# A change to a kernel

A Trainium2 kernel in Tile for eight cores. Each change is traced through the code before it is run; then its result is given, and at the end why.

## The inputs

From the reference program:

~~~python
kernel_name = 'mk_seq_postln_d1_jaxref_r4_66ff6c'
~~~

The reference program's inputs, by name, type and shape, before any split over the cores:

~~~text
L0_attn_hidden_states: bfloat16 [1, 2048, 512]
L0_attn_w_qa: bfloat16 [384, 512]
L0_attn_q_a_ln_w: bfloat16 [384]
L0_attn_w_qb: bfloat16 [3072, 384]
L0_attn_w_kva: bfloat16 [192, 512]
L0_attn_kv_a_ln_w: bfloat16 [128]
L0_attn_w_kvb: bfloat16 [4096, 128]
L0_attn_w_o: bfloat16 [512, 2048]
L0_ffn_weight: bfloat16 [512, 512]
L0_ffn_scale_weight: bfloat16 [512]
L0_ffn_bias: bfloat16 [512]
~~~

## The kernel

This version passes the check below.

~~~python
import numpy as np
import concourse.bass as bass
from concourse import mybir
from concourse.libnrt import PhysicalAddress
from concourse.replica_groups import get_dma_mask_from_physical, logical_to_physical_core_id
F32 = mybir.dt.float32
BF16 = mybir.dt.bfloat16
ACT = mybir.ActivationFunctionType
ALU = mybir.AluOpType
AX = mybir.AxisListType
GROUPS = [list(range(8))]
def input_shard_spec():
    return {}
def _tables():
    import ml_dtypes
    inv_freq = 1.0 / 10000.0 ** (np.arange(0, 64, 2, dtype=np.float32) / 64)
    t = np.arange(2048, dtype=np.float32)
    fr = np.outer(t, inv_freq.astype(np.float32)).astype(np.float32)
    cos, sin = np.cos(fr), np.sin(fr)
    qtab = np.zeros((8, 2, 128, 256), np.float32)
    for i in range(8):
        rows = np.arange(256) * 8 + i
        c, s = cos[rows].T, sin[rows].T
        qtab[i] = np.concatenate([c, c, c, c], axis=0), np.concatenate([s, s, s, s], axis=0)
    r, k = np.arange(128)[:, None] // 16, np.arange(128)[:, None] % 16
    j = np.arange(16)[None, :]
    mask = np.stack([(k < j) | ((k == j) & (r <= i)) for i in range(8)]).astype(np.float32)
    turn = np.zeros((128, 128), np.float32)
    e = np.arange(32)
    for src, dst, sign in ((0, 0, 1), (3, 0, -1), (1, 1, 1), (2, 1, 1), (1, 2, 1), (2, 2, 1), (3, 3, 1), (0, 3, -1)):
        turn[32 * src + e, 32 * dst + e] = sign
    cmn = np.concatenate([np.eye(128), turn], axis=1).astype(ml_dtypes.bfloat16)
    rank = np.broadcast_to(np.arange(8, dtype=np.float32)[:, None, None], (8, 128, 16))
    percore = np.concatenate([mask, rank, qtab[:, 0], qtab[:, 1]], axis=2).astype(ml_dtypes.bfloat16)
    return cmn, percore
def kernel(tc, ins, outs):
    nc = tc.nc
    cmn_np, percore_np = _tables()
    cmn_d = nc.inline_tensor(cmn_np, name="cmntab")
    percore_d = nc.inline_tensor(percore_np, name="coretab")
    x = ins["L0_attn_hidden_states"]
    w_qa, w_qb = ins["L0_attn_w_qa"], ins["L0_attn_w_qb"]
    w_kva, w_kvb, w_o = ins["L0_attn_w_kva"], ins["L0_attn_w_kvb"], ins["L0_attn_w_o"]
    q_ln, kv_ln = ins["L0_attn_q_a_ln_w"], ins["L0_attn_kv_a_ln_w"]
    f_w, f_s, f_b = ins["L0_ffn_weight"], ins["L0_ffn_scale_weight"], ins["L0_ffn_bias"]
    out = outs[0]
    FULL = 4096
    NOK = 8
    LMIN, LMAX = 2.0 ** -60, 2.0 ** 60
    SCALE = 192.0 ** -0.5
    with (
        tc.tile_pool(name="cst", bufs=1) as cst,
        tc.tile_pool(name="wrk", bufs=2) as wrk,
        tc.tile_pool(name="wr1", bufs=1) as wr1,
        tc.tile_pool(name="pp", bufs=3) as pp,
        tc.psum_pool(name="psS", bufs=4) as psS,
        tc.tile_pool(name="pp1", bufs=5) as pp1,
        tc.psum_pool(name="psO", bufs=1) as psO,
        tc.psum_pool(name="psM", bufs=1) as psM,
    ):
        wkva = wr1.tile([128, 2, 512], BF16, name="far")
        cmn = cst.tile([128, 256], BF16, name="cmn")
        ident, turn_m = cmn[:, 0:128], cmn[:, 128:256]
        xq = cst.tile([128, 2, 512], BF16, name="xq")
        wqa = cst.tile([128, 3, 512], BF16, name="wqa")
        ctab = cst.tile([128, 544], BF16, name="ctab")
        mk, rank_col, qcos, qsin = ctab[:, 0:16], ctab[:, 16:17], ctab[:, 32:288], ctab[:, 288:544]
        kvln = cst.tile([128, 1], BF16, name="kvln")
        qln = cst.tile([128, 3], BF16, name="qln")
        wqbn = cst.tile([128, 2, 384], BF16, name="wqbn")
        wqbp = cst.tile([128, 8, 384], BF16, name="wqbp")
        wkb = cst.tile([128, 2, 128], BF16, name="wkb")
        wvl = cst.tile([128, 2, 128], BF16, name="wvl")
        wol = cst.tile([128, 4, 256], BF16, name="wol")
        fw = cst.tile([64, 512], BF16, name="fw")
        fs = cst.tile([64, 1], BF16, name="fs")
        share = cst.tile([128, 1344], BF16, name="share")
        wovl = share[:, 0:1024].rearrange("p (h d) -> p h d", h=2)
        fpay = share[:, 1024:1344].rearrange("p (k o) -> p k o", k=5)
        eps6 = cst.tile([128, 1], F32, name="eps6")
        eps5 = cst.tile([128, 1], F32, name="eps5")
        ones = cst.tile([128, 128], BF16, name="ones")
        warm = cst.tile([128, 512], BF16, name="warm")
        pid = nc.partition_id()
        nc.scalar.dma_start(out=cmn[:], in_=cmn_d[:, :])
        nc.scalar.dma_start(out=wkva[:, 0, :], in_=w_kva[0:128, :])
        nc.scalar.dma_start(out=wkva[0:64, 1, :], in_=w_kva[128:192, :])
        nc.gpsimd.dma_start(out=kvln[:], in_=kv_ln[:].rearrange("(j p) -> p j", p=128))
        nc.gpsimd.dma_start(out=qln[:], in_=q_ln[:].rearrange("(j p) -> p j", p=128))
        xrow = x[0]
        xint = xrow.rearrange("(b p i) d -> i p b d", b=2, p=128, i=8)
        first = nc.sync.dma_start(out=xq[:], in_=xint[bass.ds(pid, 1)].squeeze(0))
        nc.scalar.preload_act_table_set("natural_log_exp_and_others")
        nc.vector.memset(ones[:], 1.0)
        nc.vector.memset(warm[:], 0.0)
        nc.vector.memset(eps6[:], 1e-6)
        zf = cst.tile([128, 1024], BF16, name="zf")
        zfin = cst.tile([128, 8, 512], BF16, name="zfin")
        fl = cst.tile([1, 2], BF16, name="fl")
        flall = cst.tile([1, 8, 2], BF16, name="flall")
        cnt = cst.tile([1, 9], F32, name="cnt")
        nc.vector.memset(fl[:], 0.0)
        nc.vector.memset(fpay[:, 4, :], 0.0)
        nc.gpsimd.memset(zfin[:], 0.0)
        nc.vector.memset(eps5[:], 1e-5)
        wqbe = w_qb[:, :].rearrange("(p e r) q -> e r p q", e=2, r=192)
        wqbi = w_qb[:, :].rearrange("(h i r) q -> i r h q", i=8, r=192)[bass.ds(pid, 1)].squeeze(0)
        wkvbi = w_kvb[:, :].rearrange("(i h r) q -> i r h q", i=8, h=2, r=256)[bass.ds(pid, 1)].squeeze(0)
        wkbi = w_kvb[:, :].rearrange("(h i r) q -> i r h q", i=8, h=2, r=256)[bass.ds(pid, 1)].squeeze(0)
        def load_pe(eng, g):
            ps = slice(2 * g, 2 * g + 4)
            for e in range(2):
                eng.dma_start(out=wqbp[64 * e:64 * e + 64, ps, :], in_=wqbe[e, 128:192, ps, :])
        with tc.issue_after(first.ins):
            nc.sync.dma_start(out=wqbn[:], in_=wqbi[0:128])
            nc.sync.dma_start(out=wkb[:], in_=wkbi[0:128])
            nc.sync.dma_start(out=wqa[:], in_=w_qa[:, :].rearrange("(j p) d -> p j d", p=128))
            nc.sync.dma_start(out=ctab[:], in_=percore_d[bass.ds(pid, 1)].squeeze(0))
            load_pe(nc.sync, 0)
        wt = psS.tile([128, 512], F32, name="S")
        for _ in range(8):
            nc.tensor.matmul(wt[:], lhsT=ones[:], rhs=warm[:], start=True, stop=True)
        def transpose_x(src, name):
            dst = cst.tile([128, 4, 256], BF16, name=name)
            for half in range(2):
                ps = psS.tile([128, 2, 256], BF16, name="S")
                for k in range(2):
                    for b in range(2):
                        c = 2 * half + k
                        nc.tensor.transpose(ps[:, k, b * 128:(b + 1) * 128], src[:, b, c * 128:(c + 1) * 128], ident)
                if half:
                    nc.scalar.copy(dst[:, 2:4], ps[:])
                else:
                    nc.vector.tensor_copy(dst[:, 0:2], ps[:])
            return dst
        wkvaT = cst.tile([128, 4, 192], BF16, name="wkvaT")
        ps = psO.tile([128, 4, 192], BF16, name="oA")
        for k in range(4):
            nc.tensor.transpose(ps[:, k, 0:128], wkva[:, 0, k * 128:(k + 1) * 128], ident)
            nc.tensor.transpose(ps[:, k, 128:192], wkva[0:64, 1, k * 128:(k + 1) * 128], ident[0:64, 0:64])
        nc.vector.tensor_copy(wkvaT[:], ps[:])
        xqT = transpose_x(xq, "xqT")
        wcl = cst.tile([128, 2, 3, 128], BF16, name="wcl")
        for h in range(2):
            ps = psM.tile([128, 3, 128], F32, name="my"[h])
            for j in range(3):
                nc.tensor.matmul(ps[:, j, :], lhsT=wqbn[:, h, j * 128:(j + 1) * 128], rhs=wkb[:, h, :], start=True,
                                 stop=True)
            (nc.vector.tensor_copy if h else nc.scalar.copy)(wcl[:, h], ps[:])
        wqaT = cst.tile([128, 4, 384], BF16, name="wqaT")
        for j in range(3):
            ps = psS.tile([128, 4, 128], BF16, name="S")
            for k in range(4):
                nc.tensor.transpose(ps[:, k, :], wqa[:, j, k * 128:(k + 1) * 128], ident)
            (nc.scalar.copy if j == 1 else nc.vector.tensor_copy)(wqaT[:, :, j * 128:(j + 1) * 128], ps[:])
        lat = psO.tile([128, 256], F32, name="oB")
        kpe = psO.tile([64, 256], F32, name="oA")
        for k in range(4):
            nc.tensor.matmul(lat[:], lhsT=wkvaT[:, k, 0:128], rhs=xqT[:, k, :], start=(k == 0), stop=(k == 3))
        for k in range(4):
            nc.tensor.matmul(kpe[:], lhsT=wkvaT[:, k, 128:192], rhs=xqT[:, k, :], start=(k == 0), stop=(k == 3))
        sqk = wr1.tile([128, 256], BF16, name="sqk")
        nc.scalar.activation(sqk[:], lat[:], ACT.Square)
        ssk = psM.tile([128, 256], F32, name="m")
        pay = cst.tile([128, 512], BF16, name="pay")
        kcs = wr1.tile([128, 256], BF16, name="kcs")
        nc.vector.tensor_mul(kcs[0:64], kpe[:], qcos[0:64])
        nc.vector.tensor_mul(kcs[64:128], kpe[:], qsin[0:64])
        sq = wr1.tile([128, 3, 256], BF16, name="sq")
        cqr = cst.tile([128, 3, 256], BF16, name="cqr")
        for j in range(3):
            cq = psS.tile([128, 256], F32, name="S")
            for k in range(4):
                nc.tensor.matmul(cq[:], lhsT=wqaT[:, k, j * 128:(j + 1) * 128], rhs=xqT[:, k, :],
                                 start=(k == 0), stop=(k == 3))
            nc.scalar.activation(sq[:, j], cq[:], ACT.Square)
            nc.vector.tensor_scalar_mul(cqr[:, j, :], cq[:], qln[:, j:j + 1])
            if j == 0:
                nc.tensor.matmul(ssk[:], lhsT=ones[:], rhs=sqk[:], start=True, stop=True)
                rk = wr1.tile([128, 256], F32, name="rk")
                nc.scalar.activation(rk[:], ssk[:], ACT.Ln, bias=eps6[:], scale=1.0 / 128)
                nc.scalar.activation(rk[:], rk[:], ACT.Exp, scale=-0.5)
            elif j == 1:
                kro = psM.tile([128, 256], F32, name="m")
                nc.tensor.matmul(kro[:], lhsT=turn_m, rhs=kcs[:], start=True, stop=True)
                nc.vector.scalar_tensor_tensor(pay[:, 0:256], lat[:], kvln[:], rk[:], ALU.mult, ALU.mult)
        nc.scalar.copy(pay[:, 256:512], kro[:])
        wp = cst.tile([128, 3, 8, 128], BF16, name="wp")
        turn = [0]
        def bank(shape, dt, hot):
            turn[0] += 1
            names = ("m", "y") if not hot else ("m", "S", "y", "S")
            n = names[turn[0] % len(names)]
            return (psS if n == "S" else psM).tile(shape, dt, name=n)
        def proj_wp(g, hot):
            pt = bank([128, 2, 3, 128], BF16, hot)
            for p in range(2):
                for j in range(3):
                    nc.tensor.transpose(pt[:, p, j], wqbp[:, 2 * g + p, j * 128:(j + 1) * 128], ident)
            (nc.scalar.copy if hot and g else nc.vector.tensor_copy)(wp[:, :, 2 * g:2 * g + 2, :].rearrange("c j p d -> c p j d"), pt[:])
        for g in range(2):
            proj_wp(g, True)
        ssq = psO.tile([128, 256], F32, name="oB")
        for j in range(3):
            nc.tensor.matmul(ssq[:], lhsT=ones[:], rhs=sq[:, j, :], start=(j == 0), stop=(j == 2))
        rq = wr1.tile([128, 256], F32, name="rq")
        nc.scalar.activation(rq[:], ssq[:], ACT.Ln, bias=eps6[:], scale=1.0 / 384)
        nc.scalar.activation(rq[:], rq[:], ACT.Exp, scale=-0.5)
        cqn = cst.tile([128, 3, 256], BF16, name="cqn")
        for j in range(3):
            nc.vector.tensor_mul(cqn[:, j, :], cqr[:, j, :], rq[:])
        nc.vector.tensor_mul(qcos, qcos, rq[:])
        nc.vector.tensor_mul(qsin, qsin, rq[:])
        kvall = wr1.tile([128, 8, 512], BF16, name="Sx")
        keys = cst.tile([128, 2, 16, 128], BF16, name="keys")
        vall = cst.tile([128, 16, 128], BF16, name="vall")
        last_dve = [None]
        def gather_keys(g):
            for rot in range(2):
                src = kvall[:, :, 256 * rot + 64 * g:256 * rot + 64 * g + 64].rearrange("p r (b k) -> p b r k", b=4)
                last_dve[0] = nc.vector.tensor_copy(keys[:, rot, 4 * g:4 * g + 4, :].rearrange("p b (r k) -> p b r k", r=8), src)
        def make_v(g):
            ps = psM.tile([128, 4, 128], BF16, name="my"[g % 2])
            for b in range(4):
                nc.tensor.transpose(ps[:, b, :], keys[:, 0, 4 * g + b, :], ident)
            nc.vector.tensor_copy(vall[:, 4 * g:4 * g + 4, :], ps[:])
        wc = cst.tile([128, 16, 3, 128], BF16, name="wc")
        wcr = wc[:].rearrange("p (h r) j d -> p h r (j d)", h=2)
        wclr = wcl[:].rearrange("p h j d -> p h (j d)")
        with tc.collective(replica_groups=GROUPS, shared_outs=[kvall[:], wc[:]], sems=3) as cc:
            inc0 = cc.remote_dma_broadcast_einops(wcr[:, 0], wclr[:, 0], remote_sem=cc.sems[0], repeat="R p f -> S p R f")
            inc1 = cc.remote_dma_broadcast_einops(kvall[:], pay[:], remote_sem=cc.sems[1], repeat="R p f -> S p R f")
            inc2 = cc.remote_dma_broadcast_einops(wcr[:, 1], wclr[:, 1], remote_sem=cc.sems[2], repeat="R p f -> S p R f")
            with tc.issue_after(cc.last_trigger.ins):
                load_pe(nc.gpsimd, 2)
                nc.gpsimd.dma_start(out=wvl[:], in_=wkvbi[128:256])
                nc.gpsimd.dma_start(
                    out=wol[:],
                    in_=w_o[:, :].rearrange("(t p) (i c) -> i p t c", p=128, i=8)[bass.ds(pid, 1)].squeeze(0),
                )
                mine = f_w[:, :].rearrange("(i o) d -> i o d", i=8)[bass.ds(pid, 1)].squeeze(0)
                nc.gpsimd.dma_start(out=fw[:], in_=mine)
                nc.gpsimd.dma_start(out=fs[:], in_=f_s[:].rearrange("(i o u) -> i o u", i=8, u=1)[bass.ds(pid, 1)].squeeze(0))
                nc.gpsimd.dma_start(out=fpay[1:2, 4, :], in_=f_b[:].rearrange("(i o) -> i o", i=8)[bass.ds(pid, 1)])
            cc.wait_inc(cc.sems[0], inc0, acquire=[wcr[:, 0]])
            cc.wait_inc(cc.sems[1], inc1, acquire=[kvall[:]])
            cc.wait_inc(cc.sems[2], inc2, acquire=[wcr[:, 1]])
        qn = cst.tile([128, 16, 256], BF16, name="qn")
        qp = cst.tile([128, 8, 2, 256], BF16, name="qp")
        qpv = qp[:].rearrange("d p e q -> d (p e) q")
        def proj_qp(g, hot):
            pe = bank([128, 2, 256], F32, hot)
            for p in range(2):
                for j in range(3):
                    nc.tensor.matmul(pe[:, p], lhsT=wp[:, j, 2 * g + p, :], rhs=cqr[:, j, :], start=(j == 0),
                                     stop=(j == 2))
            qe = wrk.tile([128, 2, 256], BF16, name="qe")
            nc.scalar.copy(qe[:], pe[:])
            with tc.issue_after(last_dve[0].ins):
              for e in range(2):
                for d, tab in ((0, qcos), (1, qsin)):
                    nc.vector.tensor_mul(qp[64 * d:64 * d + 64, 2 * g:2 * g + 2, e, :], qe[64 * e:64 * e + 64],
                                         tab[64 * e:64 * e + 64].unsqueeze(1).broadcast_to([64, 2, 256]))
        def proj_qn(h, hot):
            pq = bank([128, 2, 256], F32, hot)
            for e in range(2):
                for j in range(3):
                    nc.tensor.matmul(pq[:, e, :], lhsT=wc[:, h + e, j, :], rhs=cqn[:, j, :], start=(j == 0),
                                     stop=(j == 2))
            (nc.vector.tensor_copy if (h // 2) % 2 and not hot else nc.scalar.copy)(qn[:, h:h + 2, :], pq[:])
        gather_keys(0)
        for g in range(2):
            proj_qp(g, True)
        for h in range(0, 8, 2):
            proj_qn(h, True)
        woT = wr1.tile([128, 2, 512], BF16, name="Pn")
        shared = cst.tile([128, 8, 1344], BF16, name="shared")
        wov = shared[:, :, 0:1024].rearrange("p r (h d) -> p r h d", h=2)
        fwT = shared[:, :, 1024:1344].rearrange("p r (k o) -> p k r o", k=5)
        fws = wr1.tile([64, 512], BF16, name="far")
        fsum = cst.tile([64, 1], F32, name="fsum")
        fsb = cst.tile([64, 1], BF16, name="fsb")
        def wo_t(h):
            ps = bank([128, 512], BF16, False)
            for t in range(4):
                nc.tensor.transpose(ps[:, t * 128:(t + 1) * 128], wol[:, t, h * 128:(h + 1) * 128], ident)
            nc.vector.tensor_copy(woT[:, h, :], ps[:])
        def wov_mm(h):
            ps = bank([128, 512], F32, False)
            nc.tensor.matmul(ps[:], lhsT=wvl[:, h, :], rhs=woT[:, h, :], start=True, stop=True)
            nc.vector.tensor_copy(wovl[:, h, :], ps[:])
        def ffn_t():
            nc.vector.tensor_scalar(fws[:], fw[:], fs[:], 0.0, ALU.mult, ALU.add, accum_out=fsum[:])
            nc.vector.tensor_copy(fsb[:], fsum[:])
            ps = bank([128, 4, 64], BF16, False)
            for k in range(4):
                nc.tensor.transpose(ps[:, k, :], fws[:, k * 128:(k + 1) * 128], ident[0:64, 0:64])
            nc.vector.tensor_copy(fpay[:, 0:4, :], ps[:])
            ps = bank([1, 64], F32, False)
            nc.tensor.matmul(ps[:], lhsT=fsb[:], rhs=ident[0:64, 0:64], start=True, stop=True)
            nc.vector.tensor_copy(fpay[0:1, 4, :], ps[:])
        def share_weights():
            with tc.collective(replica_groups=GROUPS, shared_outs=[shared[:]], sems=1) as cc:
                (recv,) = cc.sems
                inc = cc.remote_dma_broadcast_einops(shared[:], share[:], remote_sem=recv, repeat="R p f -> S p R f")
                cc.wait_inc(recv, inc, acquire=[shared[:]])
        fill = []
        for g in (2, 3):
            fill.append([lambda g=g: proj_wp(g, False)])
            fill.append([lambda g=g: proj_qp(g, False)])
            fill.append([lambda h=4 * g: proj_qn(h, False)])
            fill.append([lambda h=4 * g + 2: proj_qn(h, False)])
        fill.append([lambda: wo_t(0), lambda: wo_t(1)])
        fill.append([lambda: wov_mm(0), lambda: wov_mm(1)])
        fill.append([ffn_t, share_weights])
        acc_t, o_t, oT_t, y_t = {}, {}, {}, {}
        last_mm = [None]
        held = []
        def emit_scores(u):
            pair, quads, kb, t0, t1 = u
            n = len(quads)
            q0 = max(t0, 16 * (kb - 8 * pair))
            qs = slice(128 * pair + q0, 128 * pair + t1)
            if u[:2] == (1, (0, 1)) and kb in (1, 5, 9):
                gather_keys((kb + 3) // 4)
            KT, KP = keys[:, 0, kb, :], keys[:, 1, kb, :]
            Ss = [psS.tile([128, 4, 128], F32, name="S") for _ in quads]
            for S, qd in zip(Ss, quads):
                nc.tensor.matmul(S[:, :, q0:t1], lhsT=KT, rhs=qn[:, 4 * qd:4 * qd + 4, qs], start=True, stop=False)
            for S, qd in zip(Ss, quads):
                last_mm[0] = nc.tensor.matmul(S[:, :, q0:t1], lhsT=KP, rhs=qpv[:, 4 * qd:4 * qd + 4, qs], start=False, stop=True)
            P = (pp if n == 2 else pp1).tile([128, n, 4, 128], BF16, name="P%d" % n)
            for i, S in enumerate(Ss):
                nc.scalar.activation(P[:, i, :, q0:t1], S[:, :, q0:t1], ACT.Exp, scale=SCALE)
            if kb >= 8 * pair:
                Pd = P[:, :, :, q0:q0 + 16].rearrange("p g h q -> p (g h) q")
                nc.vector.tensor_mul(Pd, Pd, mk.unsqueeze(1).broadcast_to([128, 4 * n, 16]))
            return P
        def emit_pv(u, P):
            pair, quads, kb, t0, t1 = u
            n = len(quads)
            q0 = max(t0, 16 * (kb - 8 * pair))
            nkb = 8 * pair + 8
            final = quads == (3,) and pair == 1
            end = kb == 7 if final else kb == nkb - 1
            if u[:2] == (1, (0, 1)) and kb % 4 == 0:
                make_v(kb // 4)
            V = vall[:, kb, :]
            if kb == 0:
                acc_t[u[:2]] = wrk.tile([128, n, 4, 128], BF16, name="acc%d%d" % (n, pair))
                for qd in quads:
                    o_t[pair, qd] = psO.tile([128, 4, 128], F32, name="oB" if pair == 0 or qd == 1 else "oA")
            acc = acc_t[u[:2]]
            if kb == 0:
                last_dve[0] = nc.vector.tensor_copy(acc[:], P[:])
            else:
                last_dve[0] = nc.vector.tensor_add(acc[:, :, :, q0:t1], acc[:, :, :, q0:t1], P[:, :, :, q0:t1])
            for i, qd in enumerate(quads):
                nc.tensor.matmul(o_t[pair, qd][:, :, q0:t1], lhsT=V, rhs=P[:, i, :, q0:t1], start=(kb == 0),
                                 stop=end, skip_group_check=True)
            if end:
                for i, qd in enumerate(quads):
                    held.append(finish_quad(pair, qd, acc[:, i], slice(t0, t1)))
                if not final or t1 == 128:
                    for scale, _ in held:
                        scale()
                    if final:
                        o_proj(1, range(12, 16), last=True)
                        with tc.issue_after(last_mm[0].ins):
                            for _, count in held:
                                count()
                    else:
                        for _, count in held:
                            count()
                    held.clear()
        def o_proj(pair, heads, first=False, last=False, again=False):
            oT = oT_t[pair]
            if pair == 1 and not again:
                if first:
                    y_t[pair] = [psM.tile([128, 256], F32, name="y"), psO.tile([128, 256], F32, name="oB")]
                for c, yh in enumerate(y_t[pair]):
                    cs = slice(256 * c, 256 * c + 256)
                    if first:
                        nc.tensor.matmul(yh[:], lhsT=ident, rhs=xq[:, pair, cs], start=True, stop=False)
                    for h in heads:
                        last_mm[0] = nc.tensor.matmul(yh[:], lhsT=oT[:, h, :], rhs=wov[:, h // 2, h % 2, cs], start=False,
                                                      stop=(last and h == heads[-1]))
                return
            if first:
                y_t[pair] = psM.tile([128, 512], F32, name="m" if again else "y")
                nc.tensor.matmul(y_t[pair][:], lhsT=ident, rhs=xq[:, pair, :], start=True, stop=False)
            for h in heads:
                nc.tensor.matmul(y_t[pair][:], lhsT=oT[:, h, :], rhs=wov[:, h // 2, h % 2, :], start=False,
                                 stop=(last and h == heads[-1]))
        def keep_warm(n, pool=None):
            wt = psS.tile([128, 512], F32, name="S") if pool is None else psO.tile([128, 512], F32, name="oA")
            for _ in range(n):
                nc.tensor.matmul(wt[:], lhsT=ones[:], rhs=warm[:], start=True, stop=True)
        def finish_quad(pair, qd, acc, toks):
            if qd == 0:
                oT_t[pair] = wrk.tile([128, 16, 128], BF16, name="oT")
            oT = oT_t[pair]
            tail = pair == 1 and qd == 3
            ob = o_t[pair, qd]
            if not tail:
                ob = wrk.tile([128, 4, 128], F32, name="ob")
                (nc.vector.tensor_copy if qd % 2 else nc.scalar.copy)(ob[:], o_t[pair, qd][:])
            late = toks.start > 0
            n = toks.stop - toks.start
            lp = psS.tile([128, 4, n], F32, name="S") if tail else psM.tile([128, 4, n], F32, name="m")
            mm = nc.tensor.matmul(lp[:], lhsT=ones[:], rhs=acc[:, :, toks], start=True, stop=True)
            if late:
                with tc.issue_after(mm.ins):
                    keep_warm(8)
            lc = wrk.tile([128, 4, n], F32, name="lc%d" % n)
            ri = wrk.tile([128, 4, n], F32, name="ri%d" % n)
            nc.vector.tensor_scalar(lc[:], lp[:], LMIN, LMAX, ALU.max, ALU.min)
            nc.scalar.activation(ri[:], lc[:], ACT.Ln)
            nc.scalar.activation(ri[:], ri[:], ACT.Exp, scale=-1.0)
            def scale():
                nc.vector.tensor_mul(oT[:, 4 * qd:4 * qd + 4, toks], ob[:, :, toks], ri[:])
            def count():
                bad = wr1.tile([1, 4, n], F32, name="bad%d" % n)
                slot = 8 if late else 4 * pair + qd
                nc.vector.scalar_tensor_tensor(bad[:], lp[0:1], 1.0, lc[0:1], ALU.mult, ALU.is_equal,
                                               accum_out=cnt[:, slot:slot + 1])
            return scale, count
        def exact_attention(pair, oT):
            nk = 1024 * (pair + 1)
            far = wr1.tile([128, 1024], F32, name="far")
            nc.gpsimd.iota(far[:], pattern=[[1, 1024]], base=0, channel_multiplier=-8,
                           allow_small_or_imprecise_dtypes=True)
            rank_f = wrk.tile([128, 1], F32, name="rank_f")
            nc.vector.tensor_copy(rank_f[:], rank_col)
            nc.vector.tensor_scalar(far[:], far[:], rank_f[:], -3.0e38, ALU.is_gt, ALU.mult)
            for h in range(16):
                qs = slice(128 * pair, 128 * pair + 128)
                Sx = wr1.tile([128, 2048], F32, name="Sx")
                for c in range(2 * pair + 2):
                    S = psS.tile([128, 512], F32, name="S")
                    for rot, q in ((0, qn), (1, qpv)):
                        ks = keys[:, rot, 4 * c:4 * c + 4, :].rearrange("p b (r k) -> p b k r", r=8)
                        nc.tensor.matmul(S[:], lhsT=q[:, h, qs], rhs=ks, start=(rot == 0), stop=(rot == 1))
                    dst = Sx[:, 512 * c:512 * c + 512]
                    if c >= 2 * pair:
                        nc.vector.tensor_add(dst, S[:], far[:, 512 * (c - 2 * pair):512 * (c - 2 * pair) + 512])
                    else:
                        nc.vector.tensor_copy(dst, S[:])
                m = wrk.tile([128, 1], F32, name="mx")
                nc.vector.reduce_max(out=m[:], in_=Sx[:, 0:nk], axis=AX.X)
                nc.vector.tensor_scalar_sub(Sx[:, 0:nk], Sx[:, 0:nk], m[:])
                l = wrk.tile([128, 1], F32, name="lx")
                nc.scalar.activation(Sx[:, 0:nk], Sx[:, 0:nk], ACT.Exp, scale=SCALE, accum_out=l[:])
                nc.vector.reciprocal(l[:], l[:])
                Pn = wr1.tile([128, 2048], BF16, name="Pn")
                nc.vector.tensor_scalar_mul(Pn[:, 0:nk].rearrange("p (b r k) -> p b k r", r=8, k=16),
                                            Sx[:, 0:nk].rearrange("p (b k r) -> p b k r", r=8, k=16), l[:])
                o = psS.tile([128, 4, 128], F32, name="S")
                for c in range(nk // 512):
                    tp = psM.tile([128, 4, 128], BF16, name="m")
                    for b in range(4):
                        nc.tensor.transpose(tp[:, b, :], Pn[:, 512 * c + 128 * b:512 * c + 128 * b + 128], ident)
                    PT = wrk.tile([128, 4, 128], BF16, name="PT")
                    nc.vector.tensor_copy(PT[:], tp[:])
                    for b in range(4):
                        kb = 4 * c + b
                        nc.tensor.matmul(o[:, 0, :], lhsT=vall[:, kb, :],
                                         rhs=PT[:, b, :], start=(kb == 0), stop=(kb == nk // 128 - 1))
                nc.vector.tensor_copy(oT[:, h, :], o[:, 0, :])
        def stats(ys):
            n = len(ys)
            st = wrk.tile([128, n, 6], F32, name="bnst%d" % n)
            mv = wrk.tile([128, 2], F32, name="bnmv")
            for i in range(n):
                nc.vector.bn_stats(st[:, i, :], ys[i])
            nc.vector.bn_aggr(mv[:], st[:])
            return mv
        zs = [slice(512, 1024), slice(0, 512)]
        def rest(pair, again=False, tail=False):
            if tail:
                zp = [psM.tile([128, 256], F32, name="m"), psS.tile([128, 256], F32, name="S")]
                ys = [t[:] for t in y_t[pair]]
            else:
                zp = [psS.tile([128, 512], F32, name="S") if again else psM.tile([128, 512], F32, name="m")]
                ys = [y_t[pair][:]]
            w = 512 // len(zp)
            cs = [slice(w * i, w * i + w) for i in range(len(zp))]
            rcs = [slice(w // 64 * i, w // 64 * i + w // 64) for i in range(len(zp))]
            if tail:
                with tc.issue_after(last_mm[0].ins):
                    keep_warm(2, psO)
            yb = wrk.tile([128, 512], BF16, name="x1")
            for y, c in zip(ys, cs):
                nc.scalar.copy(yb[:, c], y)
            x1T = wrk.tile([128, 4, 128], BF16, name="x1T")
            mv = stats(ys)
            for half in range(2):
                ps = (psM if again or not tail else psS).tile([128, 2, 128], BF16, name="S" if tail else "y")
                for k in range(2):
                    nc.tensor.transpose(ps[:, k, :], yb[:, (2 * half + k) * 128:(2 * half + k + 1) * 128], ident)
                (nc.scalar.copy if half == 0 else nc.vector.tensor_copy)(x1T[:, 2 * half:2 * half + 2, :], ps[:])
            for z, c in zip(zp, cs):
                nc.tensor.matmul(z[:], lhsT=ident, rhs=yb[:, c], start=True, stop=False)
            ms = wrk.tile([128, 2], BF16, name="ms")
            e2 = wrk.tile([128, 1], F32, name="e2")
            lv = wrk.tile([128, 1], F32, name="lv")
            nc.vector.tensor_scalar_mul(ms[:, 0:1], mv[:, 0:1], -1.0)
            nc.scalar.activation(lv[:], mv[:, 1:2], ACT.Ln, bias=eps5[:])
            nc.scalar.activation(ms[:, 1:2], lv[:], ACT.Exp, scale=0.5)
            nc.vector.tensor_scalar(e2[:], mv[:, 1:2], 1e-5, 1e-5, ALU.add, ALU.mult)
            mp = psS.tile([2, 128], BF16, name="S") if tail else psM.tile([2, 128], BF16, name="y")
            nc.tensor.transpose(mp[:], ms[:], ident)
            mT = wrk.tile([2, 128], BF16, name="mT")
            nc.vector.tensor_copy(mT[:], mp[:])
            for z, rc in zip(zp, rcs):
                for k in range(4):
                    nc.tensor.matmul(z[:], lhsT=x1T[:, k, :], rhs=fwT[:, k, rc], start=False, stop=False)
                nc.tensor.matmul(z[:], lhsT=mT[:], rhs=fwT[0:2, 4, rc], start=False, stop=True)
            o = zf[:, zs[pair]]
            zv = stats([z[:] for z in zp])
            rs = wrk.tile([128, 1], F32, name="bnrs")
            nc.scalar.activation(rs[:], zv[:, 1:2], ACT.Ln, bias=e2[:])
            nc.scalar.activation(rs[:], rs[:], ACT.Exp, scale=-0.5)
            if tail:
                nb = wrk.tile([128, 1], F32, name="bnnb")
                nc.vector.scalar_tensor_tensor(nb[:], zv[:, 0:1], -1.0, rs[:], ALU.mult, ALU.mult)
                nc.scalar.activation(o[:, 0:256], zp[0][:], ACT.Identity, bias=nb[:], scale=rs[:])
                nc.vector.tensor_scalar(o[:, 256:512], zp[1][:], zv[:, 0:1], rs[:], ALU.subtract, ALU.mult)
            else:
                nc.vector.tensor_scalar(o, zp[0][:], zv[:, 0:1], rs[:], ALU.subtract, ALU.mult)
        def deliver_first():
            zall = wr1.tile([128, 8, 512], BF16, name="Sx")
            with tc.collective(replica_groups=GROUPS, shared_outs=[zall[:]], sems=1) as cc:
                (recv,) = cc.sems
                inc = cc.remote_dma_broadcast_einops(zall[:], zf[:, zs[0]], remote_sem=recv, repeat="R p f -> S p R f")
                cc.wait_inc(recv, inc, acquire=[zall[:]])
            nc.sync.dma_start(out=outp[0], in_=zall[:])
        def share_flags():
            good_f = wrk.tile([1, 1], F32, name="good_f")
            nc.vector.reduce_sum(out=good_f[:], in_=cnt[:], axis=AX.X)
            nc.vector.tensor_single_scalar(fl[:, 0:1], good_f[:], float(FULL), op=ALU.is_equal)
            with tc.collective(replica_groups=GROUPS, shared_outs=[flall[:]], sems=1) as cc:
                (recv,) = cc.sems
                inc = cc.remote_dma_broadcast_einops(flall[:], fl[:], remote_sem=recv, repeat="R p f -> S p R f")
                cc.wait_inc(recv, inc, acquire=[flall[:]])
            h4 = wrk.tile([1, 4, 2], F32, name="h4")
            nc.gpsimd.tensor_add(h4[:], flall[:, 0:4], flall[:, 4:8])
            h2 = wrk.tile([1, 2, 2], F32, name="h2")
            nc.gpsimd.tensor_add(h2[:], h4[:, 0:2], h4[:, 2:4])
            h1 = wrk.tile([1, 2], F32, name="h1")
            nc.gpsimd.tensor_add(h1[:], h2[:, 0], h2[:, 1])
            good = wrk.tile([1, 2], mybir.dt.int32, name="good")
            nc.gpsimd.tensor_copy(good[:], h1[:])
            return good
        def deliver_last(good):
            rv = nc.values_load(good[0:1, 0:1], min_val=0, max_val=8)
            with tc.If(rv < NOK, preferred_fallthrough_block=False):
                for pair in range(2):
                    exact_attention(pair, oT_t[pair])
                    o_proj(pair, range(16), first=True, last=True, again=True)
                    rest(pair, again=True)
                deliver_first()
            with tc.collective(replica_groups=GROUPS, shared_outs=[zfin[:]], sems=4) as cc:
                for arm in tc.SwitchCoreId([mybir.EngineType.Pool], n=128):
                    rank = arm.logical % 8
                    root = PhysicalAddress.from_phys(logical_to_physical_core_id(arm.logical - rank))
                    if rank:
                        for ps, sem in zip(halves, cc.sems):
                            cc.remote_dma(zfin[ps, rank, :], zf[ps, zs[1]], remote_sem=sem, pid=root.pnc,
                                          routing_id=root.rid,
                                          dma_engine_mask=get_dma_mask_from_physical(arm.pa.phys, root.phys))
                    else:
                        cc.wait_entry_barrier(synchronizes=[zfin[:]])
                        n = 0
                        for r in range(1, 8):
                            peer = logical_to_physical_core_id(arm.logical + r)
                            n += bin(get_dma_mask_from_physical(peer, root.phys)).count("1")
                        for ps, sem in zip(halves, cc.sems):
                            cc.wait_inc(sem, n, acquire=[zfin[ps]])
            nc.sync.dma_start(out=outp[1][:, 0, :], in_=zf[:, zs[1]])
            for ps in halves:
                nc.sync.dma_start(out=outp[1][ps, 1:8], in_=zfin[ps, 1:8])
        halves = [slice(32 * i, 32 * i + 32) for i in range(4)]
        outp = out[0].rearrange("(b p i) d -> b p i d", b=2, p=128, i=8)
        units = [(1, (0, 1), kb, 0, 128) for kb in range(16)]
        short = [(0, (qd,), kb, 0, 128) for qd in range(4) for kb in range(8)]
        for kb in range(16):
            units += [(1, (2,), kb, 0, 128)] + short[2 * kb:2 * kb + 2]
        p3 = len(units)
        order = [0, 1, 2, 3, 4, 8, 9, 10, 11, 12, 13, 14, 15]
        units += [(1, (3,), kb, 0, 128) for kb in order]
        units += [(1, (3,), kb, t0, t1) for t0, t1 in ((0, 64), (64, 128)) for kb in (5, 6, 7)]
        after = {
            1: lambda: o_proj(0, range(8), first=True),
            2: lambda: o_proj(0, range(8, 16), last=True),
            3: lambda: (rest(0), deliver_first()),
            7: lambda: o_proj(1, range(6), first=True),
            10: lambda: o_proj(1, range(6, 12)),
        }
        pending = []
        for i, u in enumerate(units):
            pending.append((u, emit_scores(u)))
            while sum(len(v[1]) for v, _ in pending) > 2:
                emit_pv(*pending.pop(0))
            if i < 16 and u[2] >= 4:
                with tc.issue_after(last_mm[0].ins), tc.issue_after(last_dve[0].ins):
                    for _ in range(2):
                        for f in (fill.pop(0) if fill else ()):
                            f()
            if i - p3 in after:
                after[i - p3]()
        for v in pending:
            emit_pv(*v)
        good = share_flags()
        rest(1, tail=True)
        deliver_last(good)
~~~

## The check

Each version is built for the chip and then run in the instruction-level simulator with its race detector on. The run must end, and the outputs must be finite and agree with the reference within bounds. A version can fail by a data race, a semaphore race, a deadlock, NaN or inf, wrong values, a read of memory that it has not written, or a refusal by the build. The simulator fills memory that was never written with NaN and refuses most reads of bytes that still belong to an earlier tile. Tile gives a tile its slot at its first write; tiles of one tag take their slots in the order in which the code first writes them, while other ready work may be reordered; a deadlock over slots is found when the kernel is built.

## Change 1, to the kernel above

~~~diff
--- before.py
+++ after.py
@@ -362,15 +362,16 @@
                 for i, qd in enumerate(quads):
                     held.append(finish_quad(pair, qd, acc[:, i], slice(t0, t1)))
                 if not final or t1 == 128:
-                    for scale, _ in held:
-                        scale()
                     if final:
+                        with tc.issue_after(last_dve[0].ins):
+                            for scale, _ in held:
+                                scale()
                         o_proj(1, range(12, 16), last=True)
-                        with tc.issue_after(last_mm[0].ins):
-                            for _, count in held:
-                                count()
+                        for _, count in held:
+                            count()
                     else:
-                        for _, count in held:
+                        for scale, count in held:
+                            scale()
                             count()
                     held.clear()
         def o_proj(pair, heads, first=False, last=False, again=False):
@@ -414,11 +415,11 @@
                     keep_warm(8)
             lc = wrk.tile([128, 4, n], F32, name="lc%d" % n)
             ri = wrk.tile([128, 4, n], F32, name="ri%d" % n)
-            nc.vector.tensor_scalar(lc[:], lp[:], LMIN, LMAX, ALU.max, ALU.min)
+            last_dve[0] = nc.vector.tensor_scalar(lc[:], lp[:], LMIN, LMAX, ALU.max, ALU.min)
             nc.scalar.activation(ri[:], lc[:], ACT.Ln)
             nc.scalar.activation(ri[:], ri[:], ACT.Exp, scale=-1.0)
             def scale():
-                nc.vector.tensor_mul(oT[:, 4 * qd:4 * qd + 4, toks], ob[:, :, toks], ri[:])
+                last_dve[0] = nc.vector.tensor_mul(oT[:, 4 * qd:4 * qd + 4, toks], ob[:, :, toks], ri[:])
             def count():
                 bad = wr1.tile([1, 4, n], F32, name="bad%d" % n)
                 slot = 8 if late else 4 * pair + qd
@@ -467,11 +468,13 @@
                         nc.tensor.matmul(o[:, 0, :], lhsT=vall[:, kb, :],
                                          rhs=PT[:, b, :], start=(kb == 0), stop=(kb == nk // 128 - 1))
                 nc.vector.tensor_copy(oT[:, h, :], o[:, 0, :])
-        def stats(ys):
+        def stats(ys, srcs=None):
             n = len(ys)
             st = wrk.tile([128, n, 6], F32, name="bnst%d" % n)
             mv = wrk.tile([128, 2], F32, name="bnmv")
             for i in range(n):
+                if srcs:
+                    nc.scalar.copy(ys[i], srcs[i])
                 nc.vector.bn_stats(st[:, i, :], ys[i])
             nc.vector.bn_aggr(mv[:], st[:])
             return mv
@@ -490,10 +493,12 @@
                 with tc.issue_after(last_mm[0].ins):
                     keep_warm(2, psO)
             yb = wrk.tile([128, 512], BF16, name="x1")
-            for y, c in zip(ys, cs):
-                nc.scalar.copy(yb[:, c], y)
             x1T = wrk.tile([128, 4, 128], BF16, name="x1T")
-            mv = stats(ys)
+            if tail:
+                mv = stats([yb[:, c] for c in cs], ys)
+            else:
+                nc.scalar.copy(yb[:], ys[0])
+                mv = stats(ys)
             for half in range(2):
                 ps = (psM if again or not tail else psS).tile([128, 2, 128], BF16, name="S" if tail else "y")
                 for k in range(2):
@@ -515,6 +520,7 @@
             for z, rc in zip(zp, rcs):
                 for k in range(4):
                     nc.tensor.matmul(z[:], lhsT=x1T[:, k, :], rhs=fwT[:, k, rc], start=False, stop=False)
+            for z, rc in zip(zp, rcs):
                 nc.tensor.matmul(z[:], lhsT=mT[:], rhs=fwT[0:2, 4, rc], start=False, stop=True)
             o = zf[:, zs[pair]]
             zv = stats([z[:] for z in zp])
~~~

### Trace

1. The diff, hunk by hunk.
 - `emit_pv`: in the final case both `scale()` calls run inside `issue_after(last_dve[0].ins)`, and `count()` loses its `issue_after(last_mm[0].ins)`. In the other case scale and count are interleaved per quad. Touched: `oT`, `ob`, `ri`, `lp` (tag "S" or "m"), `lc`, `bad*`, `cnt`.
 - `finish_quad`: the `lc` clamp and the `scale` multiply now store themselves in `last_dve[0]`.
 - `stats`: an optional `srcs`, with a ScalarE copy before each `bn_stats`.
 - `rest`, copies: the tail path copies inside `stats` and takes statistics from bf16 `yb`; the other path makes one 512-wide copy and takes statistics from PSUM.
 - `rest`, z matmuls: the `mT` matmuls move to a second loop, touching `zp` (tags "m" and "S" in the tail).

2. Which instruction does the new edge point at? The final units are `(1,(3,),kb,0,64)` for kb 5, 6, 7 and then `(…,64,128)`. At kb=7 of the first half `end` holds, `finish_quad(...0:64)` runs, and `not final or t1 == 128` is false, so `held` has one entry. At kb=7 of the second half `finish_quad(...64:128)` runs, and its last DVE line sets `last_dve[0]` to the second `lc` clamp, lc2. `issue_after(last_dve[0].ins)` is evaluated on entry, so the `last_dve` assignment inside `scale` cannot move the target. Both scales get a same-engine edge to lc2.

3. Can that edge close a cycle? lc2 needs lp2; lp2 needs `ones`, `acc[:, :, 64:128]` and an "S" slot. `acc` comes from adds written earlier. None of these reads `oT` columns of heads 12 to 15, which are what the two scales write. Scale 2 already depended on lc2 through `ri`. Scale 1 is merely held behind lc2. The `lc64` and `ri64` tags have two bufs and two tiles, so lc2 does not need scale 1 or count 1 to free anything.

4. Can the "S" slot for lp2 depend on a held instruction? There are four slots. lp1 keeps one until count 1. Score tiles are released by their Exp activations, which depend on no scale. lp2 takes another slot and `keep_warm(8)` another, freed once its matmuls end. Count 1 needs only lp1 and lc1 and carries no edge now. The next "S" writes are those of `rest`: two transposes, `zp[1]`, `mp`. Even with lp1 and lp2 held for a while, the counts run on DVE without needing anything from `rest`. No cycle.

5. Does dropping the order edge on count lose a data order? `count` reads `lp[0:1]` and `lc[0:1]` and writes `bad64` (one buf, two writers in turn) and `cnt[:, 7:8]` then `cnt[:, 8:9]`. The slots are 4+3=7 for the first half and 8 for the late half, distinct. `share_flags` reads `cnt` after both in program order, and Tile tracks the access. The removed edge was NoSync, an issue order for DVE; no data wait went with it.

6. Non-final groups, worst case `(1,(0,1))` with two entries. lp of quads 0 and 1 share tag "m" with one buf. lp(1) can be written only after lp(0) is released, that is after count(0), which is traced later than lc(1). Is there a block? scale(0) and count(0) need only quad 0's tiles, and ready work may pass the waiting lc(1). The new trace order scale 0, count 0, scale 1, count 1 puts count(0) ahead of scale(1), which waits on lc(1) through `ri`. The former order was scale 0, scale 1, count 0. No `issue_after` surrounds this arm, so no edge forces count(0) behind lc(1). `bad128` first writes stay in the order quad 0, quad 1.

7. Do the new `last_dve` values leak into another `issue_after`? Its users are `proj_qp` and the fill loop, both under `i < 16`. With two quads per unit, the PV of kb=15 is emitted at i=16, when the third score quad makes the sum 3 > 2. So the first `finish_quad` follows every fill. The 11 fill entries, popped two per trip from i=4, are gone by i=9. The remaining reader is the final arm, where step 2 names the target. Closed.

8. Does o_proj still see scaled heads? `o_proj(1, range(12, 16), last=True)` follows the `with` block in program order and reads `oT[:, h, :]`, all 128 tokens, written by scale 1 (0:64) and scale 2 (64:128). RAW tracking covers it. `y_t[1]` was started at `after[7]`, so the accumulation groups are unchanged.

9. `stats(..., ys)` in the tail: `ys` is the list `yb[:, 0:256]`, `yb[:, 256:512]`; `srcs` are two [128,256] PSUM views. Trip 0: ScalarE writes `yb[:, 0:256]`, then DVE reads it; trip 1 likewise for 256:512. Both halves are written before their reads, and the later transposes read all of `yb` after both. ScalarE reads fp32 PSUM and writes bf16 SBUF, which is legal. `bn_stats` now has a bf16 SBUF input, at most 256 wide, and an fp32 output `st[:, i, :]`. The Trainium skill says VectorE computes in fp32 internally and converts inputs; it gives no separate dtype rule for this instruction. The output is not low precision.

10. Is the result still accurate? The mean and variance now describe rounded y rather than fp32 y. The residual in z is also `ident` times `yb`, and `x1T` is a transpose of `yb`, so the statistics match the data actually used. Rounding error per element is about 2^-9 relative, averaged over 512 elements in the mean. `ms` is itself rounded to bf16 afterwards, a larger error on the mean. `e2` is an epsilon term. The effect is far below the bf16 noise already present.

11. The non-tail path: `ys[0]` is `y_t[pair][:]`, [128,512], and `yb[:]` is [128,512]. This equals the former one-trip loop with `cs[0]` = 0:512. `stats(ys)` has `srcs=None` and skips the copy. The `again` calls pass `tail=False` and take the same branch. The later `stats([z[:] ...])` has no `srcs` either.

12. z accumulation after the split: z0 gets ident (start), four x1T matmuls, then `mT` (stop); z1 the same. In the tail z0 sits in psM "m" and z1 in psS "S", different banks, so the interleaved groups cannot clear each other's written-bits; the Trainium skill on PSUM limits the clearing to one bank. `rc` is bound anew in the second loop, with 0:4 and 4:8, and `fwT[0:2, 4, rc]` supplies 256 columns. "S" first-write order in `rest` is still transposes, z1, mp.

13. Weighing. The riskiest new access is the edge holding scale 1 behind lc2, closed by the lp2 line, which reads only `ones` and `acc` and draws on four "S" slots. Next is `bn_stats` on bf16 `yb`, written by `nc.scalar.copy(ys[i], srcs[i])` just before. No step left a fault. The forecast is a pass; the residual doubt is a build-time slot order around count and the dtype of `bn_stats`.

Verdict before the run: it passes the check (chance of passing: 88 in 100).

### Result

The version passed the check.

## Why change 1 passed

A near version deadlocked:

~~~text
concourse.bass_interp.DeadlockException: Deadlock detected!
Tile m_754 (needed by I-755, InstMatmult from kernel.py::409) is waiting for a slot of tag 'm' (without tag= or offset=, a tile's tag is its name) of pool 'psM' (bufs=1); all of that tag's slots are held by m_745.
Tile ob_870 (needed by I-871, InstTensorCopy from kernel.py::405) is waiting for a slot of tag 'ob' (without tag= or offset=, a tile's tag is its name) of pool 'wrk' (bufs=2); all of that tag's slots are held by ob_743, ob_752.
[cut]
~~~

From that version to this one:

~~~diff
--- before.py
+++ after.py
@@ -363,11 +363,14 @@
                     held.append(finish_quad(pair, qd, acc[:, i], slice(t0, t1)))
                 if not final or t1 == 128:
-                    with tc.issue_after(last_dve[0].ins):
-                        for scale, _ in held:
+                    if final:
+                        with tc.issue_after(last_dve[0].ins):
+                            for scale, _ in held:
+                                scale()
+                        o_proj(1, range(12, 16), last=True)
+                        for _, count in held:
+                            count()
+                    else:
+                        for scale, count in held:
                             scale()
-                    if final:
-                        o_proj(1, range(12, 16), last=True)
-                    with tc.issue_after(last_dve[0].ins):
-                        for _, count in held:
                             count()
                     held.clear()
@@ -472,5 +475,5 @@
             for i in range(n):
                 if srcs:
-                    nc.vector.tensor_copy(ys[i], srcs[i])
+                    nc.scalar.copy(ys[i], srcs[i])
                 nc.vector.bn_stats(st[:, i, :], ys[i])
             nc.vector.bn_aggr(mv[:], st[:])
~~~

The place most easily broken is the non-final group `(1, (0, 1))`, where `held` has two entries. Both `lp` tiles carry tag "m" of `psM` (bufs=1), so the second ones-matmul can write only after quad 0's `count()` has read its `lp`. The passing version keeps that possible: `for scale, count in held:` stands under no `issue_after`, so quad 0's scale and count need only quad 0's tiles and may run ahead of the second `lc` clamp.

The near version wrapped both loops in `with tc.issue_after(last_dve[0].ins):` for every group. The diff leaves `finish_quad` alone, so there too the clamp and the scale store themselves in `last_dve[0]`: the first target is quad 1's clamp, and the later target is quad 1's scale, which is behind it. Quad 0's count then waits for quad 1's clamp, that for the second matmul, and that for the slot which quad 0's count must free. The message shows this: `m_754` waits for `m_745`, the sole slot; `ob_743` and `ob_752` are likely the two quads' `ob`, held because the scales cannot run.

In the final arm the edge stays, harmless: that `lp` uses tag "S" with four slots. The rule comes from the message and the printed `bufs`.

On a chip. No chip run of this version is shown, and a pass in the simulator leaves that open.

The trace in hindsight. The forecast was right. Step 6 decided it: it found the one-slot tag "m", quad 0's count as its release, and the missing edge in that arm. Steps 3 and 4 close the same question for the final arm with four "S" slots.

Step 5 is false in a detail: "The removed edge was NoSync, an issue order for DVE". `issue_after` gives an edge only to instructions on its target's engine. `last_mm[0]` is a TensorE matmul and `count()` issues only a VectorE instruction, so the removed block gave `count()` no edge at all. The step's conclusion, that no data order is lost, stands.

Step 7 is loose in one place: `proj_qp` is not only "under `i < 16`", since its calls for g = 0 and 1 come before the unit loop, which is earlier still. Its counts stand: 11 entries, two per trip from i=4, are used up at i=9, and the PV of kb=15 is emitted at i=16.

Step 9 rested partly on a guess about the dtype of `bn_stats`; the pass settles it for the build and simulator, along with the slot order doubted in step 13.

To carry over. When `issue_after` is put around work that releases a tile of a one-slot tag, check whether the edge's target itself waits for a later tile of that tag; do it for each group size, here two quads on `psM` "m" against the four-slot "S" of the tail.
